# A change to a kernel

A Trainium2 kernel in raw Bass. Each change is traced through the code before it is run; then its result is given, and at the end why.

## The inputs

From the reference program:

~~~python
kernel_name = 'mk_adj_ffn_d4_adj_r2_01db31'
~~~

The reference program's inputs, by name, type and shape:

~~~text
x: float32 [2048, 128]
adj: int32 [2048, 2048]
L0_gnn_W: float32 [128, 128]
L0_gnn_a: float32 [256, 1]
L0_ffn_Wg: float32 [128, 8]
L0_ffn_bg: float32 [8]
L0_ffn_W1: float32 [8, 128, 256]
L0_ffn_b1: float32 [8, 256]
L0_ffn_W2: float32 [8, 256, 128]
L0_ffn_b2: float32 [8, 128]
L1_gnn_W: float32 [128, 128]
L1_gnn_a: float32 [256]
L1_ffn_W_in: float32 [128, 644]
L1_ffn_conv_w: float32 [384, 4]
L1_ffn_conv_b: float32 [384]
L1_ffn_dt_bias: float32 [4]
L1_ffn_A_log: float32 [4]
L1_ffn_D: float32 [4]
L1_ffn_norm_w: float32 [256]
L1_ffn_W_out: float32 [256, 128]
L1_ffn_W_lin: float32 [128, 128]
L1_ffn_b_lin: float32 [128]
L2_gnn_weight: float32 [256, 128]
L2_gnn_bias: float32 [128]
L2_ffn_Wg: float32 [8, 128]
L2_ffn_bg: float32 [8]
L2_ffn_W1: float32 [8, 512, 128]
L2_ffn_b1: float32 [8, 512]
L2_ffn_W2: float32 [8, 128, 512]
L2_ffn_b2: float32 [8, 128]
L3_gnn_W: float32 [128, 128]
L3_gnn_a: float32 [256, 1]
L3_gnn_wtrans: float32 [256, 128]
L3_ffn_W_fx: float32 [512, 128]
L3_ffn_b_fx: float32 [512]
L3_ffn_W_x: float32 [512, 128]
L3_ffn_b_x: float32 [512]
L3_ffn_W_slice: float32 [64, 64]
L3_ffn_b_slice: float32 [64]
L3_ffn_temperature: float32 [1, 8, 1, 1]
L3_ffn_hy_in_w: float32 [1168, 512]
L3_ffn_hy_conv_w: float32 [640, 3]
L3_ffn_hy_conv_b: float32 [640]
L3_ffn_hy_dt_bias: float32 [8]
L3_ffn_hy_A_log: float32 [8]
L3_ffn_hy_D: float32 [8]
L3_ffn_hy_fcD_w: float32 [8, 512]
L3_ffn_hy_norm_w: float32 [512]
L3_ffn_hy_out_w: float32 [512, 512]
L3_ffn_out_w: float32 [128, 512]
L3_ffn_out_b: float32 [128]
~~~

## The kernel

This version passes the check below. Parts that the changes do not touch are left out, as marked.

~~~python
from contextlib import ExitStack
import numpy as np
import concourse.bass as bass
from concourse import mybir
F32 = mybir.dt.float32
BF16 = mybir.dt.bfloat16
F32R = mybir.dt.float32r
I32 = mybir.dt.int32
ALU = mybir.AluOpType
ACT = mybir.ActivationFunctionType
AX = mybir.AxisListType
P = 128
N = 2048
D = 128
NT = N // P
NG = N // 512
EPS = 1e-5
SLOPE = 0.2
RISE = 1.0 - SLOPE
CLAMP = 75.0 / RISE
E = 8
HC = {"L0": 2, "L2": 4}
# ... lines 23 to 27 left out
DI = 256
NH = 4
HD = DI // NH
# ... lines 31 to 35 left out
STAGES = ["gnn0", "moe0", "gnn1", "mamba", "sage", "moe2", "gnn3", "slice"]
def program(nc, t, outs):
    with ExitStack() as ctx:
        def sb(name, shape, dt=F32):
            return ctx.enter_context(nc.sbuf_tensor(name, shape, dt))
        sems = {}
        reused = {"stored": ("x_in0", 16), "comb_out": ("x_in1", 16), "comb8": ("x_in2", 16), "comb_b1": ("x_in3", 16),
                  "s_norm": ("g_in", 16), "s_q": ("g_own", 4), "s_AT": ("g_r", 4),
# ... lines 44 to 49 left out
        def S(name):
            name = reused.get(name, (name,))[0]
            if name not in sems:
                sems[name] = ctx.enter_context(nc.semaphore(name))
            return sems[name]
        x = sb("x", [P, NT, D])
        hT = sb("hT", [P, N])
        adjT = sb("adjT", [P, NT, N], BF16)
        ps = ctx.enter_context(nc.psum_tensor("ps", [P, 8, 512], F32))
        ident = sb("ident", [P, P])
        zeros = sb("zeros", [P, 256], BF16)
        stats = sb("stats", [P, NT, 6])
        mean_var = sb("mean_var", [P, NT, 2])
# ... lines 63 to 68 stand in the diff
        gat_values = gat_pack[:, 390:902].rearrange("p (v d) -> p v d", v=4)
        value_w = sb("value_w", [P, 4, D + 2])
        scores = sb("scores", [P, 2, NT])
        extremes = sb("extremes", [NT, 2])
        bound = sb("bound", [P, 2])
        rise_at = sb("rise_at", [P, 2, NT])
        Rcol = sb("Rcol", [P, 2, NT])
        s2_rel = sb("s2_rel", [P, 2, NT])
        KF = sb("KF", [P, 2, NT])
# ... lines 78 to 118 left out
        z_gate = part(NT * DI).rearrange("p (i d) -> p i d", d=DI)
        y_rows = part(NT * D).rearrange("p (i d) -> p i d", d=D)
# ... lines 121 to 123 left out
        x_dt = part(2 * DI).rearrange("p (b n) -> p b n", b=2)
        x_decayed = part(2 * DI).rearrange("p (b n) -> p b n", b=2)
        x_skip = part(2 * DI).rearrange("p (b n) -> p b n", b=2)
        y_gated = part(2 * DI).rearrange("p (b n) -> p b n", b=2)
        y_T = part(2 * DI).rearrange("p (b n) -> p b n", b=2)
        state = part(2 * DI, 64).rearrange("p (b n) -> p b n", b=2)
# ... lines 130 to 134 left out
        y_a = sb("y_a", [P, DI])
        y_b = sb("y_b", [P, DI])
        z_tanh = sb("z_tanh", [P, 2, DI])
        y_square = sb("y_square", [P, DI])
        tri = sb("tri", [P, P])
        after = sb("after", [P, P])
        ones = sb("ones", [P, P])
        win_x = sb("win_x", [P, 384])
        win_zd = sb("win_zd", [P, DI + NH])
# ... lines 144 to 154 left out
        sumsq = sb("sumsq", [P, NT])
        sage_w = sb("sage_w", [P, 2 * D])
# ... lines 157 to 210 left out
        hz, hy_b, hy_mix = (Gf[0:SG, N + q * SI:N + (q + 1) * SI] for q in range(3))
        hy_tdA, hy_dec = s_logit[0:SG], s_exp[0:SG]
        s_max = sb("s_max", [P, 2, SH])
        s_sum = sb("s_sum", [P, 2, SH])
        s_rec = sb("s_rec", [P, 2, SH])
        before = sb("before", [SG, SG])
# ... lines 217 to 222 stand in the diff
                dve.wait_ge(S(f"x_in{c}"), 16)
            else:
                dve.wait_ge(S("x_updates"), need[STAGES[n - 1]] + UPDATES[STAGES[n - 1]] // NG * (c + 1))
            for i in range(4 * c, 4 * c + 4):
                dve.bn_stats(stats[:, i, :], x[:, i, :]).then_inc(S("stats"), 1)
# ... lines 228 to 244 stand in the diff
            norm_ring_free(dve, n, c)
            for i in range(4 * c, 4 * c + 2):
# ... lines 247 to 253 stand in the diff
                act.activation(norm_row(n, i), x[:, i, :], ACT.Identity, bias=shift[:, i:i + 1],
                               scale=rstd[:, i:i + 1]).then_inc(S("h_rows_act"), 1)
        def norm_tensor(pe, n, c, bank):
            for i in range(4 * c, 4 * c + 4):
                if i < 4 * c + 2:
                    pe.wait_ge(S("h_rows"), 8 * n + 2 * c + i % 4 + 1)
                else:
                    pe.wait_ge(S("h_rows_act"), 8 * n + 2 * c + i % 4 - 1)
                pe.transpose(ps[:, bank, (i % 4) * P:(i % 4 + 1) * P], norm_row(n, i), ident[:, :])\
                    .then_inc(S("h_turned"), 1)
# ... lines 264 to 286 stand in the diff
        VAL = {"L0": [0], "L1": [1], "L3": [2, 3]}
        SEG0 = {"L0": 0, "L1": NG, "L3": 2 * NG}
        PASSES = {"L0": 1, "L1": 1, "L3": 2}
        def gat_segments(L):
            return [(SEG0[L] + c * PASSES[L] + sign, c, sign) for c in range(NG) for sign in range(PASSES[L])]
        def value_banks(c):
# ... lines 293 to 309 left out
        def gat_tensor(pe, L, n):
            l, v = GAT[L], VAL[L]
            pe.wait_ge(S("value_w"), 2)
            def values(c):
                hT_ready(pe, n, c)
# ... lines 315 to 317 left out
                for i in range(4):
                    mm = pe.matmul(ps[:, b0 + i // 2, i % 2 * w:(i % 2 + 1) * w],
                                   hT[:, (4 * c + i) * P:(4 * c + i + 1) * P], value_w[:, v[0], :],
# ... lines 321 to 326 left out
                for i in range(4):
                    mm = pe.matmul(ps[:, 2 + i // 2, i % 2 * D:(i % 2 + 1) * D],
                                   hT[:, (4 * c + i) * P:(4 * c + i + 1) * P], value_w[:, v[1], 0:D],
                                   start=True, stop=True)
                mm.then_inc(S("neg_values"), 1)
            for c in range(NG):
                if c >= 2:
                    pe.wait_ge(S("hT"), NG * n + c - 1)
                norm_tensor(pe, n, c, c % 2)
# ... lines 336 to 358 left out
            for k, c, sign in segments:
# ... lines 360 to 365 left out
                for j in range(NT):
# ... lines 367 to 370 left out
                    if j == 14 and sign == 0 and c:
                        if L == "L0" and c >= 3:
                            pe.wait_ge(S("gate_sums"), c - 2)
                        norm_tensor(pe, n + 1, c - 1, 4 + (c - 1) % 2)
# ... lines 375 to 383 left out
            norm_tensor(pe, n + 1, NG - 1, 4 + (NG - 1) % 2)
            if L == "L0":
                gates(pe, 0, n + 1, NG - 1, 4 + (NG - 1) % 2)
        def gat_scalar(act, L, n):
# ... lines 388 to 401 left out
            for c in range(NG):
                norm_scalar(act, n, c)
                if c:
                    norm_turned(act, n, c - 1, (c - 1) % 2)
                if c >= 2:
                    keep(c - 2)
            norm_turned(act, n, NG - 1, 1)
            keep(NG - 2)
            keep(NG - 1)
            for s in range(PASSES[L]):
                sign = -1.0 if s else 1.0
                act.wait_ge(S("rise_at"), SEG0[L] // NG + s + 1)
                act.activation(Rcol[:, s, :], rise_at[:, s, :], ACT.Exp, bias=0.0 if s else -SHIFT,
                               scale=sign * RISE).then_inc(S("Rcol"), 1)
                act.wait_ge(S("s2_rel"), SEG0[L] // NG + s + 1)
                act.activation(KF[:, s, :], s2_rel[:, s, :], ACT.Exp, bias=0.0 if s else SHIFT, scale=sign)\
                    .then_inc(S("KF"), 1)
                act.activation(F[:, s, :], s2_rel[:, s, :], ACT.Exp, scale=sign * SLOPE).then_inc(S("F"), 1)
# ... lines 420 to 425 left out
            for k, c, sign in gat_segments(L):
                act.wait_ge(S("R"), k + 1)
                for j in range(NT):
# ... lines 429 to 431 left out
                    act.activation(scaled[:, j % SLOTS, :], ps[:, 6 + k % 2, :], ACT.Identity, bias=0.0,
                                   scale=KF[:, sign, j:j + 1]).then_inc(S("scaled"), 1)
                    if c and sign == 0:
# ... lines 435 to 438 left out
                        if j == 11:
                            norm_scalar(act, n + 1, c - 1)
                if c and sign == 0:
                    norm_turned(act, n + 1, c - 1, 4 + (c - 1) % 2)
# ... lines 443 to 445 left out
            norm_scalar(act, n + 1, NG - 1)
            norm_turned(act, n + 1, NG - 1, 4 + (NG - 1) % 2)
            if L == "L0":
                hT_high(act, n + 1, NG - 1)
        def gat_vector(dve, L, n):
            l = GAT[L]
            norm_stats(dve, n, 0)
            if L == "L0":
                gat_setup_vector(dve)
            for c in range(1, NG):
                norm_stats(dve, n, c)
                norm_vector(dve, n, c - 1)
            norm_vector(dve, n, NG - 1)
# ... lines 459 to 489 left out
            def attend(k, c, sign):
                dve.wait_ge(S("weights_used"), NT * (k + 1))
                b0 = 2 * (k % 2)
                dve.reciprocal(rowrec[:, k % 2, :].rearrange("p (b k) -> p b k", k=2), pair(b0, D, VC).squeeze(3))\
# ... lines 494 to 507 left out
            def add_rows(c):
                tiles = slice(4 * c, 4 * c + 4)
                at = {"L0": 0, "L1": NG, "L3": 2 * NG}[L] + c + 1
                dve.wait_ge(S("att"), at)
                if L == "L1":
                    dve.tensor_tensor(x[:, tiles, :], x[:, tiles, :], att[:, c % 2, :, :], ALU.add)\
                        .then_inc(S("x_updates"), 1)
                else:
                    dve.scalar_tensor_tensor(x[:, tiles, :], att[:, c % 2, :, :], 0.0, x[:, tiles, :],
                                             ALU.max, ALU.add).then_inc(S("elu_sum"), 1)
            def add_negative(c):
                if L == "L1":
                    return
                tiles = slice(4 * c, 4 * c + 4)
# ... lines 522 to 524 left out
                dve.scalar_tensor_tensor(x[:, tiles, :], elu[:, c % 2, :, :], 1.0, x[:, tiles, :],
                                         ALU.min, ALU.add).then_inc(S("x_updates"), 1)
            segments = gat_segments(L)
            for k, c, sign in segments:
                for j in range(NT):
# ... lines 530 to 532 left out
                    if c and sign == 0:
# ... lines 534 to 537 left out
                        if j == 7:
                            norm_stats(dve, n + 1, c - 1)
# ... lines 540 to 542 left out
                        if j == 11:
                            norm_vector(dve, n + 1, c - 1)
# ... lines 545 to 549 left out
            norm_stats(dve, n + 1, NG - 1)
            if L == "L0":
                hT_low(dve, 0, NG - 2)
            norm_vector(dve, n + 1, NG - 1)
# ... lines 554 to 566 left out
        def gates(pe, m, n, c, bank):
            pe.wait_ge(S("moe_loaded"), 16 * 9)
            hT_ready(pe, n, c)
            if c >= 2:
                pe.wait_ge(S("gate_sums"), NG * m + c - 1)
            for i in range(4):
                mm = pe.matmul(ps[:, bank, i * E:(i + 1) * E], hT[:, (4 * c + i) * P:(4 * c + i + 1) * P],
# ... lines 574 to 581 left out
        def hT_high(act, n, c):
            hT_ready(act, n, c)
            cols = slice(c * 512, (c + 1) * 512)
            act.copy(hT_parts[:, 0, cols], hT[:, cols]).then_inc(S("hT_hi"), 1)
        def hT_low(dve, m, c):
            cols = slice(c * 512, (c + 1) * 512)
            dve.wait_ge(S("hT_hi"), NG * m + c + 1)
            dve.tensor_tensor(hT_parts[:, 1, cols], hT[:, cols], hT_parts[:, 0, cols], ALU.subtract)\
                .then_inc(S("hT_lo"), 1)
        def moe_tensor(pe, L, n):
# ... lines 592 to 634 left out
            with pe.Fori(0, E // 2 - 1) as jj:
# ... lines 636 to 655 left out
        def moe_scalar(act, L, n):
# ... lines 657 to 662 left out
            with act.Fori(0, E // 2) as jj:
# ... lines 664 to 668 left out
                for i, s, c, k in items:
# ... lines 670 to 673 left out
                    act.activation(act_h[:, i % RING, :], ps[:, 4 + i % RING, :], ACT.Gelu if L == "L0" else ACT.Relu,
                                   bias=b1_T[L][:, bass.ds(jj * (2 * HC[L]) + (s * HC[L] + k), 1)])\
# ... lines 676 to 684 left out
        def moe_vector(dve, L, n):
# ... lines 686 to 714 left out
            else:
# ... lines 716 to 720 left out
                step(dve.reciprocal(p1, p1))
# ... lines 722 to 731 left out
            with dve.Fori(0, E // 2) as jj:
# ... lines 733 to 748 left out
            for c in range(NG):
                dve.wait_ge(S("out_turned"), NG * m + c + 1)
                dve.scalar_tensor_tensor(x[:, 4 * c:4 * c + 4, :], ps[:, 4 + c, :].rearrange("p (i d) -> p i d", d=D),
                                         -1.0 if L == "L0" else 0.0, x[:, 4 * c:4 * c + 4, :], ALU.add, ALU.add)\
                    .then_inc(S("x_updates"), 1)
        def moe_pool(pool, L, before_x):
            m, base, H = MOE[L], BASE[L], HC[L] * P
            pool.wait_ge(S("x_updates"), before_x)
# ... lines 757 to 766 left out
            with pool.Fori(1, E // 2) as jj:
# ... lines 768 to 770 left out
        def moe_sync(sp, L, n):
# ... lines 772 to 783 left out
            for s in range(2):
                if m:
                    sp.wait_ge(S("w_lo"), 2 * E)
                    sp.wait_ge(S("x_updates"), need["sage"])
# ... lines 788 to 793 left out
            with sp.Fori(1, E // 2) as jj:
# ... lines 795 to 801 left out
        HALO = 3
        def on_chunk(eng, g, name, k):
            eng.wait_ge(S(name), g * 4 + (k + 1 + 2))
        CHUNKS = ["m_turned", "m_rows", "m_tri_dA", "m_segsum", "m_decay", "m_mix", "m_x_dt", "m_x_decayed",
                  "m_x_skip", "m_y_parts", "m_state_new", "m_state", "m_y_sum", "m_y_skip", "m_y_gated",
                  "m_yT_turned", "m_yT", "m_out", "m_y_rows", "m_square"]
        FIRST = -1
# ... lines 809 to 817 stand in the diff
            for k in range(2):
                mm = pe.matmul(ps[:, 5, k * P:(k + 1) * P], wout_T[:, k, :], w_lin[:, :], start=True, stop=True)
            mm.then_inc(S("m_proj"), 1)
            pe.wait_ge(S("m_halved"), later("m_halved", 3))
            for i in range(NT):
                if i >= 4:
                    pe.wait_ge(S("m_z_gate"), i - 3)
                    pe.wait_ge(S("m_dt_raw"), i - 3)
                pe.matmul(ps[:, i % 4, 0:DI + NH], hT[:, i * P:(i + 1) * P], win_zd[:, :], start=True, stop=True)\
                    .then_inc(S("m_zd"), 1)
            def conv_in(g, q):
# ... lines 829 to 833 left out
                pe.matmul(ps[0:w, conv_bank(g, q), :], win_x[:, c0:c0 + w], hT[:, bass.ts(g + 1, 512)],
                          start=True, stop=True).then_inc(S("m_conv_in"), 1)
            def turn(g, i):
# ... lines 837 to 840 left out
                pe.transpose(ps[:, 4 + i % 2, DI:DI + NS], conv_out[0:NS, 2, i * P:(i + 1) * P], ident[0:NS, 0:NS])\
# ... lines 842 to 871 left out
            def body(g, last):
                def turn_y(i):
                    on_chunk(pe, g, "m_y_gated", i)
                    on_chunk(pe, g, "m_y_rows", i - 1)
                    for k in range(2):
                        mm = pe.transpose(ps[:, 3, k * P:(k + 1) * P], y_gated[:, i % 2, k * P:(k + 1) * P],
                                          ident[:, :])
                    mm.then_inc(S("m_yT_turned"), 1)
                def project(i):
                    on_chunk(pe, g, "m_yT", i)
                    for k in range(2):
                        mm = pe.matmul(ps[:, 3, DI:DI + D], y_T[:, i % 2, k * P:(k + 1) * P], w_proj[:, k, :],
                                       start=(k == 0), stop=(k == 1))
                    mm.then_inc(S("m_out"), 1)
                for i in range(4):
                    on_chunk(pe, g, "m_state", i - 1)
                    on_chunk(pe, g, "m_y_sum", i - 2)
                    pe.matmul(ps[:, i % 2, DI:2 * DI], conv_out[0:NS, 3, i * P:(i + 1) * P], state[:, i % 2, :],
                              start=True, stop=True)
                    on_chunk(pe, g, "m_mix", i)
                    on_chunk(pe, g, "m_x_dt", i)
                    for h in range(NH):
                        mm = pe.matmul(ps[:, i % 2, h * HD:(h + 1) * HD], mixm[:, i % 2, h * P:(h + 1) * P],
                                       x_dt[:, i % 2, h * HD:(h + 1) * HD], start=True, stop=True)
                    mm.then_inc(S("m_y_parts"), 1)
                    on_chunk(pe, g, "m_x_decayed", i)
                    pe.matmul(ps[0:NS, 2, 0:DI], xb_rows[:, i, DI:DI + NS], x_decayed[:, i % 2, :],
                              start=True, stop=True).then_inc(S("m_state_new"), 1)
                    if i >= 1:
                        turn_y(i - 1)
                    if not last:
                        conv_in(g, i)
                    if not (last and i >= 2):
                        segsum(g, i + 2)
                    if i >= 1:
                        project(i - 1)
                if not last:
                    front(g)
                turn_y(3)
                project(3)
            mamba_groups(pe, body)
        def mamba_scalar(act, n):
            act.wait_ge(S("mamba_loaded"), 16 * 10)
            act.activation(exp_A[:, :], small_in[:, 1, :], ACT.Exp).then_inc(S("m_expA"), 1)
            for i in range(NT):
# ... lines 917 to 919 left out
                act.activation(z_tanh[:, i % 2, :], ps[:, i % 4, 0:DI], ACT.Tanh).then_inc(S("m_z_tanh"), 1)
            act.wait_ge(S("m_dt_abs"), 1)
            act.activation(dts[:, 2, :], dts[:, 1, :], ACT.Exp, scale=-1.0).then_inc(S("m_dt_exp"), 1)
            act.wait_ge(S("m_dt_exp"), 1)
            act.activation(dts[:, 5, :], dts[:, 2, :], ACT.Ln, bias=1.0).then_inc(S("m_dt_ln"), 1)
            def seed(g, q):
# ... lines 926 to 934 left out
                act.activation(conv[0:w, q, :], ps[0:w, bank, :], ACT.Identity, bias=conv_b[0:w, q:q + 1],
                               scale=conv_w[0:w, q, HALO:HALO + 1]).then_inc(S("m_conv_seed"), 1)
# ... lines 937 to 945 left out
            def rows(g):
                for i in range(4):
# ... lines 948 to 951 left out
                    act.copy(xb_rows[:, i, :], ps[:, 4 + i % 2, 0:DI + NS]).then_inc(S("m_rows"), 1)
# ... lines 953 to 961 left out
            def body(g, last):
                def copy_turned(i):
                    on_chunk(act, g, "m_yT_turned", i)
                    on_chunk(act, g, "m_out", i - 2)
                    act.copy(y_T[:, i % 2, :], ps[:, 3, 0:DI]).then_inc(S("m_yT"), 1)
                def tail(i):
                    on_chunk(act, g, "m_square", i - 1)
                    act.activation(y_square[:, :], y_gated[:, i % 2, :], ACT.Square,
                                   accum_out=sumsq[:, bass.ds(g * 4 + i, 1)]).then_inc(S("m_square"), 1)
                    on_chunk(act, g, "m_out", i)
                    act.copy(y_rows[:, bass.ds(g * 4 + i, 1), :], ps[:, 3, DI:DI + D]).then_inc(S("m_y_rows"), 1)
# ... lines 973 to 978 stand in the diff
                        seed(g, i)
                    if not last and i >= 1:
                        tanh(g, i - 1)
                    if i >= 1:
                        tail(i - 1)
                if not last:
                    tanh(g, 3)
                    rows(g)
# ... lines 987 to 995 stand in the diff
            def tri_times(g, i):
                on_chunk(pool, g, "m_segsum", i - 2)
                pool.tensor_tensor(tri_dA[:, i % 2, :].rearrange("p (h l) -> p h l", h=NH),
                                   tri[:, :].unsqueeze(1).to_broadcast([P, NH, P]), heads(g, dts[:, 4, :], i, P),
                                   ALU.mult).then_inc(S("m_tri_dA"), 1)
            def body(g, last):
                for i in range(4):
                    on_chunk(pool, g, "m_rows", i)
                    on_chunk(pool, g, "m_y_parts", i - 2)
                    on_chunk(pool, g, "m_x_decayed", i - 2)
                    x3 = xb_rows[:, i, 0:DI].rearrange("p (h d) -> p h d", h=NH)
                    pool.tensor_tensor(x_dt[:, i % 2, :].rearrange("p (h d) -> p h d", h=NH), x3,
                                       heads(g, dts[:, 3, :], i, HD), ALU.mult).then_inc(S("m_x_dt"), 1)
                    on_chunk(pool, g, "m_y_skip", i - 2)
                    pool.tensor_tensor(x_skip[:, i % 2, :].rearrange("p (h d) -> p h d", h=NH), x3,
                                       small_in[:, 2, :].unsqueeze(2).to_broadcast([P, NH, HD]), ALU.mult)\
                        .then_inc(S("m_x_skip"), 1)
                    on_chunk(pool, g, "m_x_dt", i)
                    on_chunk(pool, g, "m_decay", i)
                    on_chunk(pool, g, "m_state_new", i - 2)
                    last_row = decay[:, i % 2, :].rearrange("p (h l) -> p h l", h=NH)[:, :, P - 1]
                    pool.tensor_tensor(x_decayed[:, i % 2, :].rearrange("p (h d) -> p h d", h=NH),
                                       x_dt[:, i % 2, :].rearrange("p (h d) -> p h d", h=NH),
                                       last_row.unsqueeze(2).to_broadcast([P, NH, HD]), ALU.mult)\
# ... lines 1020 to 1028 stand in the diff
            dve.tensor_scalar(conv_w[:, :, :], conv_w[:, :, :], 0.5, None, ALU.mult).then_inc(S("m_halved"), 1)
            dve.tensor_scalar(conv_b[:, :], conv_b[:, :], 0.5, None, ALU.mult).then_inc(S("m_halved"), 1)
            dve.wait_ge(S("m_proj"), later("m_proj", 1))
            dve.memset(ones[:, :], 1.0).then_inc(S("m_clear"), 1)
            dve.memset(conv_raw[:, :, :], 0.0).then_inc(S("m_clear"), 1)
            dve.memset(state[:, :], 0.0).then_inc(S("m_clear"), 1)
            for k in range(2):
# ... lines 1036 to 1038 left out
            for i in range(NT):
                dve.wait_ge(S("m_z_tanh"), i + 1)
                dve.tensor_copy(dts[:, 0, i * NH:(i + 1) * NH], ps[:, i % 4, DI:DI + NH]).then_inc(S("m_dt_raw"), 1)
                dve.scalar_tensor_tensor(z_gate[:, i, :], z_tanh[:, i % 2, :], 1.0, ps[:, i % 4, 0:DI],
# ... lines 1043 to 1098 left out
            def body(g, last):
                def heads(ap, rows, c, w):
                    return ap[0:rows, bass.ds(g * 16 + c * NH, NH)].unsqueeze(2).to_broadcast([rows, NH, w])
                for i in range(4):
                    b = i % 2
                    if i < 3:
                        mix(g, i + 1)
                    on_chunk(dve, g, "m_state", i - 1)
                    on_chunk(dve, g, "m_y_parts", i - 1)
                    dve.tensor_tensor(state[:, 1 - b, :].rearrange("p (h d) -> p h d", h=NH),
                                      state[:, b, :].rearrange("p (h d) -> p h d", h=NH),
                                      heads(carry[:, 1, :], NS, i, HD), ALU.mult).then_inc(S("m_state_aged"), 1)
                    on_chunk(dve, g, "m_y_parts", i)
                    on_chunk(dve, g, "m_y_sum", i - 1)
                    dve.tensor_tensor(y_a[:, :].rearrange("p (h d) -> p h d", h=NH),
                                      ps[:, b, DI:2 * DI].rearrange("p (h d) -> p h d", h=NH),
                                      heads(carry[:, 0, :], P, i, HD), ALU.mult).then_inc(S("m_y_a"), 1)
                    on_chunk(dve, g, "m_state_new", i)
                    dve.wait_ge(S("m_state_aged"), g * 4 + (i + 1))
                    dve.tensor_tensor(state[:, 1 - b, :], state[:, 1 - b, :], ps[0:NS, 2, 0:DI], ALU.add)\
                        .then_inc(S("m_state"), 1)
                    dve.wait_ge(S("m_y_a"), g * 4 + (i + 1))
                    on_chunk(dve, g, "m_y_skip", i - 1)
                    dve.tensor_tensor(y_b[:, :], y_a[:, :], ps[:, b, 0:DI], ALU.add).then_inc(S("m_y_sum"), 1)
                    if not last:
                        tap(g, i, 0)
                    on_chunk(dve, g, "m_y_sum", i)
                    on_chunk(dve, g, "m_x_skip", i)
                    on_chunk(dve, g, "m_yT_turned", i - 2)
                    on_chunk(dve, g, "m_square", i - 2)
                    dve.tensor_tensor(y_b[:, :], y_b[:, :], x_skip[:, b, :], ALU.add).then_inc(S("m_y_skip"), 1)
                    if not last:
                        tap(g, i, 1)
                    on_chunk(dve, g, "m_y_skip", i)
                    dve.tensor_tensor(y_gated[:, b, :], y_b[:, :], z_gate[:, bass.ds(g * 4 + i, 1), :], ALU.mult)\
                        .then_inc(S("m_y_gated"), 1)
                    if not last:
# ... lines 1136 to 1154 stand in the diff
            pool.tensor_tensor(x[:, :, :], x[:, :, :], bias[:, :].unsqueeze(1).to_broadcast([P, NT, D]), ALU.add)\
                .then_inc(S(name), 1)
# ... lines 1157 to 1166 stand in the diff
                b, c, q = i % 2, i // 4, i % 4
                if i >= 2:
                    pe.wait_ge(S("g_x"), i - 1)
                for j in range(NT):
                    mm = pe.matmul(ps[:, b, 0:PW], adjT[:, j, i * P:(i + 1) * P],
                                   sage_y[:, j, 0:PW], start=(j == 0), stop=(j == NT - 1))
                mm.then_inc(S("g_sums"), 1)
                if q == 2 and c >= 1:
                    if c >= 3:
                        pe.wait_ge(S("gate_sums"), NG + c - 2)
                    norm_tensor(pe, n + 1, c - 1, 4 + (c - 1) % 2)
                if q == 0 and c >= 2:
                    gates(pe, 1, n + 1, c - 2, 4 + c % 2)
            gates(pe, 1, n + 1, NG - 2, 4 + NG % 2)
            pe.wait_ge(S("gate_sums"), NG + NG - 2)
            norm_tensor(pe, n + 1, NG - 1, 4 + (NG - 1) % 2)
            gates(pe, 1, n + 1, NG - 1, 4 + (NG - 1) % 2)
        def group_of(c):
            return ps[:, 2 * c:2 * c + 2, :].rearrange("p b (k d) -> p b k d", k=2)
# ... lines 1186 to 1191 stand in the diff
            for c in range(NG):
                norm_scalar(act, n + 1, c)
                norm_turned(act, n + 1, c, 4 + c % 2)
                hT_high(act, n + 1, c)
        def sage_vector(dve, n):
            dve.wait_ge(S("g_in"), 4)
            dve.memset(sage_y[:, :, 3 * D:PW], 1.0).then_inc(S("g_y"), 1)
            for step in range(NG + 2):
                for part in range(3):
# ... lines 1201 to 1203 left out
                    a = slice(4 * c, 4 * c + 4)
# ... lines 1205 to 1220 left out
            for i in range(NT):
                b, c, q = i % 2, i // 4, i % 4
                dve.wait_ge(S("g_sums"), i + 1)
                dve.reciprocal(sage_rec[:, b:b + 1], ps[:, b, 3 * D:PW]).then_inc(S("g_rec"), 1)
# ... lines 1225 to 1228 left out
                dve.scalar_tensor_tensor(x[:, i, :], sage_sum[:, b, :], sage_rec[:, b:b + 1],
                                         x[:, i, :], ALU.mult, ALU.add).then_inc(S("x_updates"), 1)
                if q == 0 and c >= 1:
                    norm_vector(dve, n + 1, c - 1)
# ... lines 1233 to 1235 left out
                if q == 3:
                    norm_stats(dve, n + 1, c)
            gate_sums(dve, 1, NG - 2, 4 + NG % 2)
            hT_low(dve, 1, NG - 2)
            norm_vector(dve, n + 1, NG - 1)
            gate_sums(dve, 1, NG - 1, 4 + (NG - 1) % 2)
            hT_low(dve, 1, NG - 1)
        def on_tile(eng, g, name, k):
            eng.wait_ge(S(name), g * 4 + (k + 1 + 2))
# ... lines 1245 to 1249 left out
        signals = """
            y_A_min y_block y_cb y_cbm y_clear y_conv y_conv_in y_dec y_dec_cb y_dt y_dt_abs y_dt_in y_exp
            y_fD y_gT y_gT_w y_gated y_halved y_ln y_mix y_normed y_o y_q y_raw y_rms y_rows y_slice_w
# ... lines 1253 to 1264 left out
        def slice_weights_tensor(pe, before_x):
            pe.wait_ge(S("logits_loaded"), later("logits_loaded", 16 * 5))
            pe.wait_ge(S("zeros"), 1)
            pe.wait_ge(S("x_updates"), before_x)
# ... lines 1269 to 1278 left out
        def slice_groups(eng, body):
            with eng.Fori(0, NG - 1) as g:
                body(g, False)
            body(NG - 1, True)
        def slice_tensor(pe, n):
# ... lines 1284 to 1290 left out
            def body(g, last):
                for i in range(4):
                    if not (last and i >= 2):
                        logits(g, i + 2)
                    on_tile(pe, g, "s_sw", i)
                    on_tile(pe, g, "s_staged", i)
                    pe.matmul(ps[:, 2, :], s_h[:, i, :], s_sw[:, i % 2, :], start=False, stop=False,
                              skip_group_check=True).then_inc(S("s_A"), 1)
                    on_tile(pe, g, "s_swT", i - 2)
                    for k in range(4):
                        mm = pe.transpose(ps[:, 3 + i % 2, k * P:(k + 1) * P], s_sw[:, i % 2, k * P:(k + 1) * P],
                                          ident[:, :])
                    mm.then_inc(S("s_turned"), 1)
            logits(0, 0)
            logits(0, 1)
            slice_groups(pe, body)
# ... lines 1307 to 1342 left out
            pe.wait_ge(S("y_rows"), after_mamba("y_rows", 1))
# ... lines 1344 to 1369 left out
        def slice_scalar(act, n):
# ... lines 1371 to 1374 left out
            def stage(g, i, first):
# ... lines 1376 to 1379 left out
                act.copy(s_hT[:, i % 4, :], hT[:, bass.ds(g * 512 + i * P, P)]).then_inc(S("s_stagedT"), 1)
                act.copy(s_h[:, i % 4, :], h_all[:, bass.ds(g * 4 + i, 1), :]).then_inc(S("s_staged"), 1)
            hT_ready(act, n)
# ... lines 1383 to 1386 left out
            def body(g, last):
                for i in range(4):
                    if not (last and i == 3):
                        exps(g, i + 1)
                    on_tile(act, g, "s_turned", i)
                    act.copy(sw_T[:, :, bass.ds(g * 512 + i * P, P)],
                             ps[:, 3 + i % 2, :].rearrange("p (k n) -> p k n", k=4)).then_inc(S("s_swT"), 1)
                    if not last:
                        stage(g, i + 4, False)
            exps(0, 0)
            slice_groups(act, body)
            act.wait_ge(S("y_dt_abs"), after_mamba("y_dt_abs", 1))
            act.activation(hy_dt[:, 2, :], hy_dt[:, 1, :], ACT.Exp, scale=-1.0).then_inc(S("y_exp"), 1)
# ... lines 1400 to 1402 left out
            act.activation(hy_dt[:, 3, :], hy_dt[:, 2, :], ACT.Ln, bias=1.0).then_inc(S("y_ln"), 1)
# ... lines 1404 to 1412 left out
            act.activation(hz, ps[0:SG, 0, :], ACT.Tanh, scale=0.5).then_inc(S("y_z_tanh"), 1)
# ... lines 1414 to 1417 left out
            act.copy(hx_rows, ps[0:SG, 6, :]).then_inc(S("y_rows"), 1)
            act.wait_ge(S("y_gated"), after_mamba("y_gated", 1))
            act.activation(hy_b, hy_a, ACT.Square, scale=0.5, accum_out=hy_ss[:, 0:1]).then_inc(S("y_ss"), 1)
            act.wait_ge(S("y_ss"), after_mamba("y_ss", 1))
            act.activation(hy_ss[:, 0:1], hy_ss[:, 0:1], ACT.Sqrt, scale=1.0 / SI, bias=EPS).then_inc(S("y_rms"), 1)
            act.wait_ge(S("y_q"), after_mamba("y_q", 1))
            act.copy(slice_w.rearrange("p k d -> p (k d)"), ps[:, 2, :]).then_inc(S("y_slice_w"), 1)
        def slice_pool(pool, n):
            with pool.Fori(0, NG) as g:
# ... lines 1427 to 1439 left out
        def slice_vector(dve, n):
# ... lines 1441 to 1443 left out
            dve.reciprocal(temp_b, temp_b).then_inc(S("s_temp"), 1)
# ... lines 1445 to 1472 left out
            def body(g, last):
                for i in range(4):
                    b = i % 2
                    if not (last and i == 3):
                        centred(g, i + 1)
                    on_tile(dve, g, "s_exped", i)
                    on_tile(dve, g, "s_rec", i - 2)
                    dve.tensor_reduce(s_sum[:, b, :], by_head(s_exp[:, b, :]), AX.X, ALU.add)\
                        .then_inc(S("s_summed"), 1)
                    on_tile(dve, g, "s_summed", i)
                    on_tile(dve, g, "s_sw", i - 2)
                    dve.reciprocal(s_rec[:, b, :], s_sum[:, b, :]).then_inc(S("s_rec"), 1)
            centred(0, 0)
            slice_groups(dve, body)
# ... lines 1487 to 1493 left out
            dve.reciprocal(sn_rec, sn_rec).then_inc(S("s_q"), 1)
# ... lines 1495 to 1499 left out
            for k in range(4):
                for s in range(2):
                    r = slice(s * 64, s * 64 + 64)
# ... lines 1503 to 1570 left out
            dve.wait_ge(S("y_rows"), after_mamba("y_rows", 1))
# ... lines 1572 to 1580 left out
            dve.reciprocal(hy_ss[:, 1:2], hy_ss[:, 0:1]).then_inc(S("y_t"), 1)
# ... lines 1582 to 1590 left out
            for s in range(2):
                r = slice(s * 64, s * 64 + 64)
# ... lines 1593 to 1595 left out
            for c in range(NG):
                dve.wait_ge(S("s_mixed"), later("s_mixed", c + 1))
                dve.scalar_tensor_tensor(x[:, 4 * c:4 * c + 4, :], ps[:, 4 + c, :].rearrange("p (i d) -> p i d", d=D),
                                         -1.0, x[:, 4 * c:4 * c + 4, :], ALU.add, ALU.add)\
                    .then_inc(S("x_updates"), 1)
        def slice_sync(sp, before_x):
# ... lines 1602 to 1606 left out
            sp.wait_ge(S("x_updates"), before_x)
# ... lines 1608 to 1614 left out
        NORMS = {"gnn0": 0, "moe0": 1, "gnn1": 2, "mamba": 3, "sage": 4, "moe2": 5, "gnn3": 6, "slice": 7}
        UPDATES = {"gnn0": 4, "moe0": 4, "gnn1": 4, "mamba": NT, "sage": NT, "moe2": 4, "gnn3": 4, "slice": 4}
# ... lines 1617 to 1627 left out
        def _(pool):
# ... lines 1629 to 1631 left out
            adj_rows = t["adjT"].rearrange("(j p) n -> p j n", p=P)
            for c in range(NG):
                for q in range(2):
                    js, cols = slice(8 * q, 8 * q + 8), slice(c * 512, (c + 1) * 512)
                    pool.dma_start(adjT[:, js, cols], adj_rows[:, js, cols]).then_inc(S(f"adj_landed{c}"), 16)
            for s in STAGES:
                if s[:3] == "moe":
# ... lines 1639 to 1645 stand in the diff
                    add_to_rows(pool, NORMS[s], sage_b, "g_x_bias", "sage_loaded", 2)
        @block.sync
        def _(sp):
            sp.dma_start(gat_pack[:, :], t["gat_pack"]).then_inc(S("gat_loaded"), 16)
            x_in = t["x"].rearrange("(i p) d -> p i d", p=P)
            for c in range(NG):
                sp.dma_start(x[:, 4 * c:4 * c + 4, :], x_in[:, 4 * c:4 * c + 4, :]).then_inc(S(f"x_in{c}"), 16)
# ... lines 1653 to 1660 left out
            for dst, name in ((tri, "tri"), (after, "after"), (win_x, "L1_win_x"), (win_zd, "L1_win_zd"),
                              (conv_w, "L1_conv_w"), (conv_b, "L1_conv_b"), (wout_T, "L1_wout_T"),
                              (w_lin, "L1_W_lin"), (norm_w, "L1_norm_w")):
                sp.dma_start(dst[tuple([slice(None)] * len(dst.shape))], t[name]).then_inc(S("mamba_loaded"), 16)
            sp.dma_start(small_in[:, :, :], t["L1_small"].partition_broadcast(P)).then_inc(S("mamba_loaded"), 16)
            sp.dma_start(b_lin[:, :], t["L1_b_lin"].partition_broadcast(P)).then_inc(S("bias_loaded"), 16)
            sp.dma_start(sage_w[:, :], t["L2_gnn_w"]).then_inc(S("sage_loaded"), 16)
            sp.dma_start(sage_b[:, :], t["L2_gnn_bias"].partition_broadcast(P)).then_inc(S("sage_loaded"), 16)
            for s in STAGES:
# ... lines 1670 to 1673 left out
                if s == "slice":
                    slice_sync(sp, need[s])
            sp.wait_ge(S("moe_loaded"), 16 * 9)
            parts = NG if STAGES[-1] == "slice" else 1
            for c in range(parts):
                sp.wait_ge(S("x_updates"), x_total - parts + c + 1)
                tiles = slice(c * NT // parts, (c + 1) * NT // parts)
                sp.dma_start(outs[0].rearrange("(i p) d -> p i d", p=P)[:, tiles, :], x[:, tiles, :])\
                    .then_inc(S("stored"), 16)
            sp.wait_ge(S("stored"), later("stored", 16 * parts))
# ... lines 1684 to 1691 stand in the diff
                    moe_vector(dve, "L" + s[3], NORMS[s])
                if s == "mamba":
                    mamba_vector(dve, NORMS[s])
                if s == "slice":
                    slice_vector(dve, NORMS[s])
                if s == "sage":
                    sage_vector(dve, NORMS[s])
# ... lines 1699 to 1706 stand in the diff
                    moe_scalar(act, "L" + s[3], NORMS[s])
                if s == "mamba":
                    mamba_scalar(act, NORMS[s])
                if s == "sage":
                    sage_scalar(act, NORMS[s])
                if s == "slice":
                    slice_scalar(act, NORMS[s])
        @block.tensor
        def _(pe):
            gat_setup_tensor(pe)
# ... lines 1717 to 1724 stand in the diff
                    moe_tensor(pe, "L" + s[3], NORMS[s])
                if s == "mamba":
                    mamba_tensor(pe, NORMS[s])
                if s == "slice":
                    slice_tensor(pe, NORMS[s])
                if s == "sage":
                    sage_tensor(pe, NORMS[s])
def kernel(**inputs):
# ... lines 1733 to 1736 left out
    a = {k: _np.asarray(v) for k, v in inputs.items()}
# ... lines 1738 to 1754 left out
    arrays["L1_win_x"] = c(win[:, DI:DI + 384])
    arrays["L1_win_zd"] = c(_np.concatenate([win[:, :DI], win[:, DI + 384:]], axis=1))
# ... lines 1757 to 1797 left out
~~~

## The check

Each version is built for the chip and then run in the instruction-level simulator with its race detector on. The run must end, and the outputs must be finite and agree with the reference within bounds. A version can fail by a data race, a semaphore race, a deadlock, NaN or inf, wrong values, a read of memory that it has not written, or a refusal by the build. The simulator fills memory that was never written with NaN and refuses most reads of bytes that still belong to an earlier tile. The race detector takes semaphore waits and drains, with what follows from them, as order. Queue order serves between TensorE's matmuls and transposes, except in the row-tile case below; on another engine it does not order a compute instruction's write after an earlier compute instruction's read, whatever the distance. It also counts as data races, when nothing orders them, two engines on one PSUM bank and 32-partition quadrant, reads included; two matmuls from different row tiles of one tiling mode into one bank and quadrant; and two Pool instructions in which different Q7 cores both read or both write the same 16 partitions, the cores being counted from each operand's start partition. A wait on an engine's compute instruction covers its earlier compute instructions. Most reads of SBUF or PSUM bytes last written under another tensor's name are refused, padding included.

## Change 1, to the kernel above

~~~diff
--- before.py
+++ after.py
@@ -63,6 +63,7 @@
         std = sb("std", [P, NT])
         rstd = sb("rstd", [P, NT])
         shift = sb("shift", [P, NT])
+        power = sb("power", [P, 4])
         gat_pack = sb("gat_pack", [P, 902])
         gat_wT = gat_pack[:, 0:384].rearrange("p (l d) -> p l d", l=3)
         gat_a = gat_pack[:, 384:390].rearrange("p (l k) -> p l k", l=3)
@@ -217,6 +218,8 @@
         low = sb("low", [SG, SG])
         block = ctx.enter_context(nc.Block())
         def norm_row(n, i):
+            if n == 4:
+                return y_rows[:, i, :]
             return h_all[:, i, :] if n == 7 else h_ring[:, i % 8, :]
         def norm_stats(dve, n, c):
             if n == 0:
@@ -228,17 +231,24 @@
             for i in range(4 * c, 4 * c + 4):
                 dve.wait_ge(S("stats"), NT * n + i + 1)
                 dve.bn_aggr(mean_var[:, i, :], stats[:, i, :]).then_inc(S("mean_var"), 1)
+        def norm_pool(pool, n, c):
+            tiles = slice(4 * c, 4 * c + 4)
+            pool.wait_ge(S("mean_var"), NT * n + 4 * (c + 1))
+            pool.tensor_scalar(std[:, tiles], mean_var[:, tiles, 1], EPS, None, ALU.add).then_inc(S("std"), 1)
+            pool.wait_ge(S("std"), NG * n + c + 1)
+            pool.tensor_tensor(rstd[:, tiles], std[:, tiles], power[:, :], ALU.pow).then_inc(S("rstd"), 1)
         def norm_std(act, n, c):
             tiles = slice(4 * c, 4 * c + 4)
             act.wait_ge(S("mean_var"), NT * n + 4 * (c + 1))
             act.activation(std[:, tiles], mean_var[:, tiles, 1], ACT.Sqrt, bias=EPS).then_inc(S("std"), 1)
         def norm_ring_free(eng, n, c):
-            if c >= 2:
+            if c >= 2 and n != 4:
                 eng.wait_ge(S("h_turned"), NT * n + 4 * (c - 1))
         def norm_vector(dve, n, c):
             tiles = slice(4 * c, 4 * c + 4)
-            dve.wait_ge(S("std"), NG * n + c + 1)
-            dve.reciprocal(rstd[:, tiles], std[:, tiles]).then_inc(S("rstd"), 1)
+            if n != 4:
+                dve.wait_ge(S("std"), NG * n + c + 1)
+                dve.reciprocal(rstd[:, tiles], std[:, tiles]).then_inc(S("rstd"), 1)
             dve.wait_ge(S("rstd"), NG * n + c + 1)
             dve.scalar_tensor_tensor(shift[:, tiles], mean_var[:, tiles, 0], -1.0, rstd[:, tiles],
                                      ALU.mult, ALU.mult).then_inc(S("shift"), 1)
@@ -247,7 +257,8 @@
                 dve.tensor_scalar(norm_row(n, i), x[:, i, :], mean_var[:, i, 0:1], rstd[:, i:i + 1],
                                   ALU.subtract, ALU.mult).then_inc(S("h_rows"), 1)
         def norm_scalar(act, n, c):
-            norm_std(act, n, c)
+            if n != 4:
+                norm_std(act, n, c)
             act.wait_ge(S("shift"), NG * n + c + 1)
             norm_ring_free(act, n, c)
             for i in range(4 * c + 2, 4 * c + 4):
@@ -264,23 +275,6 @@
         def norm_turned(act, n, c, bank):
             act.wait_ge(S("h_turned"), NT * n + 4 * (c + 1))
             act.copy(hT[:, c * 512:(c + 1) * 512], ps[:, bank, :]).then_inc(S("hT"), 1)
-        def whole_norm_vector(dve, n):
-            norm_stats(dve, n, 0)
-            for c in range(1, NG):
-                norm_stats(dve, n, c)
-                norm_vector(dve, n, c - 1)
-            norm_vector(dve, n, NG - 1)
-        def whole_norm_scalar(act, n):
-            for c in range(NG):
-                norm_scalar(act, n, c)
-                if c:
-                    norm_turned(act, n, c - 1, 6 + (c - 1) % 2)
-            norm_turned(act, n, NG - 1, 7)
-        def whole_norm_tensor(pe, n):
-            for c in range(NG):
-                if c >= 2:
-                    pe.wait_ge(S("hT"), NG * n + c - 1)
-                norm_tensor(pe, n, c, 6 + c % 2)
         def hT_ready(eng, n, c=NG - 1):
             eng.wait_ge(S("hT"), NG * n + c + 1)
         GAT = {"L0": 0, "L1": 1, "L3": 2}
@@ -809,9 +803,8 @@
         def conv_bank(g, q):
             return q if g is FIRST else 5
         def mamba_groups(eng, body):
-            with eng.Fori(0, NG - 1) as g:
-                body(g, False)
-            body(NG - 1, True)
+            for g in range(NG):
+                body(g, g == NG - 1)
         def mamba_tensor(pe, n):
             pe.wait_ge(S("mamba_loaded"), 16 * 10)
             hT_ready(pe, n)
@@ -973,6 +966,8 @@
                 for i in range(4):
                     if not (last and i == 3):
                         decays(g, i + 1)
+                    if i == 3 and g:
+                        norm_scalar(act, n + 1, g - 1)
                     if i >= 1:
                         copy_turned(i - 1)
                     if not last:
@@ -987,9 +982,8 @@
                 copy_turned(3)
                 tail(3)
             mamba_groups(act, body)
-            act.wait_ge(S("m_square"), NT + 2)
-            act.activation(sumsq[:, :], sumsq[:, :], ACT.Sqrt, scale=1.0 / DI, bias=EPS).then_inc(S("m_rms"), 1)
-        def mamba_pool(pool):
+            norm_scalar(act, n + 1, NG - 1)
+        def mamba_pool(pool, n):
             pool.wait_ge(S("m_dA"), 1)
             def heads(g, ap, c, w):
                 return ap[:, bass.ds(g * 16 + c * NH, NH)].unsqueeze(2).to_broadcast([P, NH, w])
@@ -1020,9 +1014,24 @@
                         .then_inc(S("m_x_decayed"), 1)
                     if not (last and i >= 2):
                         tri_times(g, i + 2)
+                    if i == 1 and g:
+                        roots(g - 1)
+                    if i == 3 and g:
+                        norm_pool(pool, n + 1, g - 1)
+            def roots(g):
+                tiles = slice(4 * g, 4 * g + 4)
+                on_chunk(pool, g, "m_square", 3)
+                pool.tensor_scalar(sumsq[:, tiles], sumsq[:, tiles], 1.0 / DI, EPS, ALU.mult, ALU.add)\
+                    .then_inc(S("m_rms"), 1)
+                pool.wait_ge(S("m_rms"), g + 1)
+                pool.tensor_tensor(sumsq[:, tiles], sumsq[:, tiles], power[:, :], ALU.pow).then_inc(S("m_rms_inv"), 1)
+            pool.memset(power[:, :], -0.5).then_inc(S("power"), 1)
+            pool.wait_ge(S("power"), 1)
             tri_times(0, 0)
             tri_times(0, 1)
             mamba_groups(pool, body)
+            roots(NG - 1)
+            norm_pool(pool, n + 1, NG - 1)
         def mamba_vector(dve, n):
             dve.wait_ge(S("mamba_loaded"), 16 * 10)
             dve.tensor_scalar(win_zd[:, 0:DI], win_zd[:, 0:DI], 0.5, None, ALU.mult).then_inc(S("m_halved"), 1)
@@ -1136,19 +1145,29 @@
                         tap(g, i, 2)
                         if i:
                             silu(g, i - 1)
+                    if g:
+                        if i == 1:
+                            add_outputs(g - 1)
+                        if i == 2:
+                            norm_stats(dve, n + 1, g - 1)
+                        if i == 3:
+                            norm_vector(dve, n + 1, g - 1)
                 if not last:
                     silu(g, 3)
                     masked(g)
                     mix(g, 4)
+            def add_outputs(g):
+                if g == 0:
+                    dve.wait_ge(S("m_x_bias"), 1)
+                dve.wait_ge(S("m_rms_inv"), g + 1)
+                on_chunk(dve, g, "m_y_rows", 3)
+                for i in range(4 * g, 4 * g + 4):
+                    dve.scalar_tensor_tensor(x[:, i, :], y_rows[:, i, :], sumsq[:, i:i + 1], x[:, i, :],
+                                             ALU.mult, ALU.add).then_inc(S("x_updates"), 1)
             mamba_groups(dve, body)
-            dve.wait_ge(S("m_rms"), 1)
-            dve.reciprocal(sumsq[:, :], sumsq[:, :]).then_inc(S("m_rms_inv"), 1)
-            dve.wait_ge(S("m_y_rows"), NT + 2)
-            dve.wait_ge(S("m_x_bias"), 1)
-            dve.wait_ge(S("m_rms_inv"), 1)
-            for i in range(NT):
-                dve.scalar_tensor_tensor(x[:, i, :], y_rows[:, i, :], sumsq[:, i:i + 1], x[:, i, :],
-                                         ALU.mult, ALU.add).then_inc(S("x_updates"), 1)
+            add_outputs(NG - 1)
+            norm_stats(dve, n + 1, NG - 1)
+            norm_vector(dve, n + 1, NG - 1)
         def add_to_rows(pool, n, bias, name, loaded, count):
             hT_ready(pool, n)
             pool.wait_ge(S(loaded), 16 * count)
@@ -1157,10 +1176,19 @@
         PW = 3 * D + 1
         def sage_tensor(pe, n):
             pe.wait_ge(S("sage_loaded"), 16 * 2)
-            hT_ready(pe, n)
-            for i in range(NT):
-                pe.matmul(ps[:, i // 2, (i % 2) * 2 * D:(i % 2 + 1) * 2 * D], hT[:, i * P:(i + 1) * P], sage_w[:, :],
-                          start=True, stop=True).then_inc(S("g_in"), 1)
+            def inputs(c):
+                hT_ready(pe, n, c)
+                for i in range(4 * c, 4 * c + 4):
+                    pe.matmul(ps[:, i // 2, (i % 2) * 2 * D:(i % 2 + 1) * 2 * D], hT[:, i * P:(i + 1) * P],
+                              sage_w[:, :], start=True, stop=True).then_inc(S("g_in"), 1)
+            for c in range(NG):
+                if c >= 2:
+                    pe.wait_ge(S("hT"), NG * n + c - 1)
+                norm_tensor(pe, n, c, 6 + c % 2)
+                if c:
+                    inputs(c - 1)
+            hT_ready(pe, n, NG - 1)
+            inputs(NG - 1)
             pe.wait_ge(S("g_y"), 2 * NG + 1)
             pe.wait_ge(S("g_own"), 1)
             for i in range(NT):
@@ -1186,6 +1214,8 @@
         def four(ap):
             return ap.rearrange("p (b k) d -> p b k d", k=2)
         def sage_scalar(act, n):
+            for c in range(NG):
+                norm_turned(act, n, c, 6 + c % 2)
             for c in range(NG):
                 act.wait_ge(S("g_in"), 4 * c + 4)
                 act.copy(four(sage_y[:, 4 * c:4 * c + 4, 0:D]), group_of(c)[:, :, :, 0:D]).then_inc(S("g_y1"), 1)
@@ -1639,7 +1669,7 @@
                     moe_pool(pool, "L" + s[3], need["moe0" if s == "moe0" else "sage"])
                 if s == "mamba":
                     add_to_rows(pool, NORMS[s], b_lin, "m_x_bias", "bias_loaded", 1)
-                    mamba_pool(pool)
+                    mamba_pool(pool, NORMS[s])
                 if s == "slice":
                     slice_pool(pool, NORMS[s])
                 if s == "sage":
@@ -1684,8 +1714,6 @@
         @block.vector
         def _(dve):
             for s in STAGES:
-                if s == "sage":
-                    whole_norm_vector(dve, NORMS[s])
                 if s[:3] == "gnn":
                     gat_vector(dve, "L" + s[3], NORMS[s])
                 if s[:3] == "moe":
@@ -1699,8 +1727,6 @@
         @block.scalar
         def _(act):
             for s in STAGES:
-                if s == "sage":
-                    whole_norm_scalar(act, NORMS[s])
                 if s[:3] == "gnn":
                     gat_scalar(act, "L" + s[3], NORMS[s])
                 if s[:3] == "moe":
@@ -1717,8 +1743,6 @@
             for s in STAGES:
                 if s == "slice":
                     slice_weights_tensor(pe, need[s])
-                if s == "sage":
-                    whole_norm_tensor(pe, NORMS[s])
                 if s[:3] == "gnn":
                     gat_tensor(pe, "L" + s[3], NORMS[s])
                 if s[:3] == "moe":
~~~

### Trace

1. The diff in order.
- New SBUF `power` [P, 4].
- `norm_row` for n == 4 now returns `y_rows[:, i, :]` instead of `h_ring`.
- New `norm_pool`: Pool computes `std`, then `rstd` by `ALU.pow`. For n == 4, `norm_vector` and `norm_scalar` skip the ScalarE square root and VectorE reciprocal, and `norm_ring_free` is skipped.
- The three `whole_norm_*` functions go.
- `mamba_groups` becomes a Python loop over g = 0..3.
- ScalarE mamba body: `norm_scalar(act, n + 1, g - 1)` at i == 3, directly after `decays`; the whole-row Sqrt of `sumsq` goes.
- Pool mamba body: `roots(g - 1)` at i == 1, `norm_pool` at i == 3, plus a memset of `power`.
- VectorE mamba body: `add_outputs`, `norm_stats`, `norm_vector` at the ends of i = 1, 2, 3.
- `sage_tensor` interleaves the transposes in banks 6 and 7 with input matmuls in banks 0..7; `sage_scalar` copies the turned rows first.
- The stage dispatch follows.

2. `power`: `pool.memset(power[:, :], -0.5).then_inc(S("power"), 1)` is followed by `pool.wait_ge(S("power"), 1)` before the first use. Writer and readers are all on Pool, in SBUF, with shapes [P, 4] against slices [P, 4]. The order is closed by that wait. Whether one more semaphore name fits cannot be formed, because the `reused` table is partly left out.

3. Unrolling: g becomes 0, 1, 2, 3. `conv_bank` tests `g is FIRST` with FIRST = -1, so none of these matches. `on_chunk(eng, g, name, k)` waits 4g + k + 3: g = 0, k = 0 gives 3; g = 1, k = 3 gives 10; g = 3, k = 3 gives 18, equal to NT + 2. The counts stay consistent.

4. Pool `roots(g-1)` at g = 1: `m_square` for (0, 3) needs 0 + 3 + 1 + 2 = 6. ScalarE issues that square in `tail(3)` after the loop of group 0. Does that tail need Pool work later than i == 1 of group 1? The inputs of its square are `y_gated(3)` and `m_square(2)`. `y_gated(3)` needs `x_skip(0,3)`, issued in Pool group 0. No cycle here. `m_rms` goes to 1 and the wait is g' + 1 = 1; the in-place `pow` follows that wait.

5. VectorE `add_outputs(0)` at g = 1, i = 1 waits `m_rms_inv` 1 and `m_y_rows` 6. The former comes from Pool's i == 1, the latter from ScalarE `tail(3)` of group 0. Pool issued `tri_times(1, 3)` just before `roots`, so VectorE's next `mix` is not starved. The x updates number 4 per group, matching `UPDATES["mamba"] // NG * (c + 1)` = 16 // 4 * (c + 1).

6. `y_rows` reuse: VectorE reads tile i in `add_outputs` with an `x_updates` increment, and `norm_stats` waits for 4 updates. Then come `stats`, `mean_var`, Pool `std` and `rstd`, and the write of `norm_row`. ScalarE writes its rows after `shift`. The write-after-read is ordered by that chain.

7. VectorE against Pool at i == 3, g = 1: `norm_pool(pool, 4, 0)` waits `mean_var` NT*4 + 4 = 68, supplied by VectorE's i == 2 end. VectorE's i = 2 needs from Pool only `x_skip(1,2)`, `x_dt` and `x_decayed`, already issued. VectorE's `norm_vector(4, 0)` at i == 3 waits `rstd` 4*4 + 0 + 1 = 17, from Pool's i == 3 end. Pool at i = 3 needs `decay(1,3)`, which ScalarE issues in `decays(1,3)` at i = 2. This pair runs through.

8. ScalarE against VectorE at i == 3. The ScalarE queue in group 1, i = 3 is `decays(1, 4)`, then `norm_scalar(act, 4, 0)`, then `copy_turned(2)`, `seed(1, 3)`, `tanh(1, 2)`, `tail(2)`. `norm_scalar` starts with `act.wait_ge(S("shift"), NG * n + c + 1)` = 4*4 + 0 + 1 = 17. Who raises `shift` to 17? Earlier norms n = 0..3 gave 16; the 17th is inside `norm_vector(dve, 4, 0)`, which VectorE issues only in the `if g:` block at i == 3, the last thing in that iteration.

9. What does VectorE have to pass first in group 1, i = 3? In order: the state and y work, `tap(g, 3, 0)`, `y_skip`, `tap(g, 3, 1)`, `y_gated`, then under `if not last` `tap(g, i, 2)` and `silu(g, i - 1)` = `silu(1, 2)`, and only then `norm_vector`. Group 1 is not last, so all are issued.

10. Can those taps and that silu complete without later ScalarE work? `seed(g, q)` on ScalarE writes `conv[0:w, q, :]` with bias and the HALO tap, incrementing `m_conv_seed`; the taps accumulate onto it. For q = 3 of group 1's prefetch, `seed(1, 3)` stands behind the `shift` wait on the ScalarE queue. Likewise `silu(1, 2)` consumes `tanh(1, 2)`, issued at `if not last and i >= 1: tanh(g, i - 1)` with i = 3, again behind that wait. The bodies of `tap` and `silu` are left out, so their wait lines are not printed; the data flow requires such waits in a passing kernel, and both are called with the matching index.

11. Could the tanh or seed be supplied earlier? In group 1, i = 2, ScalarE issues `seed(1, 2)` and `tanh(1, 1)` only. `tanh(1, 2)` itself needs the taps of q = 2, issued by VectorE at i = 2. The issue positions match one for one, with no slack. `conv_in(1, 3)` on TensorE also arrives only at its i = 3, so there is no earlier source.

12. Does group 0 escape? Yes: `if i == 3 and g` is false for g = 0. Group 3 has `last` true, so neither seed nor silu stands in the way. Groups 1 and 2 have both conditions. At group 1 the cycle is: ScalarE waits `shift` 17, VectorE waits `tanh(1, 2)` or `seed(1, 3)`, and ScalarE would issue those later. The Trainium skill's page "TensorE: Matmul & The Clock Gate" gives ScalarE and VectorE strict FIFO queues, so neither can step over.

13. Remaining places. Sage banks: the transposes of chunks 2 and 3 use banks 6 and 7; `inputs(3)` writes those banks after waiting `hT` for all chunks, which is ScalarE's last copy out of bank 7. `inputs(2)` writes banks 4 and 5. Bank use is closed. Whether `sage_y` shares storage with `y_rows`, read by TensorE through chunk 3, rests on left-out lines; the memset waits only `g_in` 4. Whether another name is mapped behind `m_rms` is also in left-out lines.

14. Weighing: the cycle in steps 8 to 12 does not depend on timing and is met in the mamba stage at group 1, before sage begins. A storage overlap in sage would be only possible and later. The forecast is a hang: ScalarE stuck on `shift` and VectorE stuck on the tap or silu wait, with TensorE and Pool following.

Verdict before the run: it deadlocks (chance of passing: 7 in 100).

### Result

The version deadlocked.

~~~text
DeadlockException: Deadlock detected!
simulate(): machine quiescent with 16 timeline(s) still parked — deadlock:
  Core 0: DVE waits for ACT, ACT waits for DVE.
  The program has branches, so an instruction said to be still to come may never run.
  Core 0: DVE is stuck at I-2038 (TensorScalarPtr, kernel.py:1073): m_conv_seed (Sem212) is 11 and must be >= 12. ACT I-4620 (Activation, kernel.py:928) would add 1, but comes 7 instructions after I-4609, where ACT is stuck; 5 more instructions would add to it.
  Core 0: ACT is stuck at I-4609 (Activation, kernel.py:265): shift (Sem174) is 16 and must be >= 17. DVE I-2054 (TensorScalarPtr, kernel.py:253) would add 1, but comes 9 instructions after I-2038, where DVE is stuck; 15 more instructions would add to it.
  Core 0: SP is stuck at I-613 (DMACopy, kernel.py:770): x_updates (Sem143) is 16 and must be >= 28. DVE I-2127 (TensorScalarPtr, kernel.py:1165) would add 1, but comes 54 instructions after I-2038, where DVE is stuck; 39 more instructions would add to it.
  Core 0: PL is stuck at I-
~~~

## Trying a fix

Step 8 found it: ACT I-4609 holds shift at 16, needing 17 from DVE I-2054. Step 10's `seed(1, 3)` is I-4620; DVE I-2038 needs m_conv_seed 12, not 11. The PL line is cut. ScalarE's norm must follow `seed`, `tanh` and `tail(2)`.

~~~diff
--- before.py
+++ after.py
@@ -967,6 +967,4 @@
                     if not (last and i == 3):
                         decays(g, i + 1)
-                    if i == 3 and g:
-                        norm_scalar(act, n + 1, g - 1)
                     if i >= 1:
                         copy_turned(i - 1)
@@ -977,4 +975,6 @@
                     if i >= 1:
                         tail(i - 1)
+                    if i == 3 and g:
+                        norm_scalar(act, n + 1, g - 1)
                 if not last:
                     tanh(g, 3)
~~~

Before `norm_vector`, VectorE needs ScalarE only through `seed(g, 3)` and `tanh(g, 2)`, both now issued before the `shift` wait. `silu(g, 3)` follows `norm_vector`, so `tanh(g, 3)` may stay behind it. Pool's `norm_pool` needs nothing later from ScalarE. Counts and storage do not change. The remaining risk is a hidden fault in sage, where the `sage_y` memset waits only for `g_in` 4, or in a semaphore name mapped in the left-out part of `reused`. Chance of passing: 77 in 100.

The patched version passed the check.

The run confirms that moving the `shift` wait to the end of i == 3 cures the deadlock; a chip was not tried. The norm stays inside mamba, giving up only its early place. The forecast's "only through" is false: `y_skip` at i = 3 also waits `m_square` from `tail(1)`, already issued. "Must follow" is too strict for `tail(2)`: no printed wait of VectorE before that `norm_vector` asks for it. The place after `seed` and `tanh` is what the cycle calls for. What `tap` and `silu` need rested on left-out lines. The doubts about `sage_y` and `reused` brought no failure.

## Why change 1 failed

In-order issue decides: a wait holds back every later instruction of its engine. The Trainium skill's pages give ScalarE and VectorE strict FIFO queues, so a chip would hang too (not run). Before the change, `whole_norm_scalar` and `whole_norm_vector` ran only after all mamba groups, so no `shift` wait stood ahead of a `seed` or `tanh` that VectorE still needed.

The trace in hindsight. The forecast was right, and by the real cause. Steps 8 to 12 decided it. Step 10 named tap or silu; the message settles it as the `m_conv_seed` wait. Steps 10 and 11 rested on left-out bodies of `tap` and `silu`.

Step 7 says VectorE's i = 2 needs from Pool "only `x_skip(1,2)`, `x_dt` and `x_decayed`"; `mix(1, 3)` likely also needs `tri_dA(1, 3)`, through left-out `segsum`. Pool issues it at i = 1, so the conclusion is unharmed.

Recounted, 68, 17, 6 and 18 hold. The doubts of steps 2 and 13, semaphore names and `sage_y` storage, made no failure in the patched version, for this check.

To carry over. When next-stage work is moved into an in-order software pipeline, list for each engine what follows the new wait on its queue, and check whether the engine that signals it needs any of that first, directly or through another engine.
